# A change to a kernel

A Trainium2 kernel in raw Bass. Each change is traced through the code before it is run; then its result is given, and at the end why.

## The inputs

From the reference program:

~~~python
kernel_name = 'mk_flamingo_gated_d1_seqx_r4_c9df8a'
~~~

The reference program's inputs, by name, type and shape:

~~~text
x: float32 [16, 128, 1024]
ctx_4096: float32 [16, 128, 1024]
g_xattn: float32 [1]
g_ffn: float32 [1]
L0_xattn_Wq: float32 [1024, 1024]
L0_xattn_bq: float32 [1024]
L0_xattn_Wk: float32 [1024, 1024]
L0_xattn_bk: float32 [1024]
L0_xattn_Wv: float32 [1024, 1024]
L0_xattn_bv: float32 [1024]
L0_xattn_interference: float32 [16, 4, 4]
L0_xattn_amp: float32 [1]
L0_xattn_Wo: float32 [1024, 1024]
L0_xattn_bo: float32 [1024]
L0_ffn_W_org: float32 [1024, 1024]
L0_ffn_lora_down: float32 [8, 1024, 64]
L0_ffn_lora_up: float32 [8, 64, 1024]
L0_ffn_lora_keys: float32 [8, 128]
L0_ffn_Wq: float32 [128, 1024]
~~~

## The kernel

This version passes the check below. Parts that the changes do not touch are left out, as marked.

~~~python
from contextlib import ExitStack
import concourse.bass as bass
from concourse import mybir
F32 = mybir.dt.float32
F32R = mybir.dt.float32r
ALU = mybir.AluOpType
ACT = mybir.ActivationFunctionType
AX = mybir.AxisListType
P = 128
EPS = 1e-5
class Job:
    def __init__(self, pe, dve, act=None, reads=0, pe_wait=None, act_wait=None, dve_wait=None,
                 act_pre=None, dve_pre=None, passed=None,
                 alone=False):
        self.pe, self.dve, self.act, self.reads = pe, dve, act, reads
        self.pe_wait, self.act_wait, self.dve_wait = pe_wait, act_wait, dve_wait
        self.act_pre, self.dve_pre, self.passed, self.alone = act_pre, dve_pre, passed, alone
class Line:
    def __init__(self, banks, filled, scaled, emptied):
        self.banks, self.jobs = banks, []
        self.filled, self.scaled, self.emptied = filled, scaled, emptied
    def add(self, job):
        self.jobs.append(job)
        return len(self.jobs)
    def bank(self, n):
        return self.banks[n % len(self.banks)]
    def last_use(self, i):
        return max(n for n, job in enumerate(self.jobs) if job.pe and n % len(self.banks) == i) + 1
    def wait_filled(self, eng, end):
        eng.wait_ge(self.filled, sum(1 for job in self.jobs[:end] if job.pe))
    def run_tensor(self, pe, start=0, end=None):
        ring = len(self.banks)
        for n, job in list(enumerate(self.jobs))[start:end]:
            need = max(n + 1 - ring, job.reads, 0)
            if job.pe:
                if need:
                    pe.wait_ge(self.emptied, need)
                if job.pe_wait:
                    job.pe_wait(pe)
                job.pe(self.bank(n)).then_inc(self.filled, 1)
    def run_scalar(self, act, start=0, end=None):
        for n, job in list(enumerate(self.jobs))[start:end]:
            if job.act_pre:
                job.act_pre(act)
            if job.act:
                if job.pe:
                    self.wait_filled(act, n + 1)
                if job.act_wait:
                    job.act_wait(act)
                job.act(self.bank(n)).then_inc(self.scaled, 1)
    def run_vector(self, dve, start=0, end=None):
        scaled = sum(1 for job in self.jobs[:start] if job.act)
        for n, job in list(enumerate(self.jobs))[start:end]:
            if job.dve_pre:
                job.dve_pre(dve)
            if job.act:
                scaled += 1
                dve.wait_ge(self.scaled, scaled)
            elif job.dve and not job.alone:
                self.wait_filled(dve, n + 1)
            if job.dve_wait:
                job.dve_wait(dve)
            if job.dve:
# ... lines 64 to 70 stand in the diff
    DK = D // (NH * NM)
    HM = NH * NM
    NE, R, _ = lora_up.shape
    NK = w_key.shape[0]
    T = NB * S
    KC = D // P
    GB = 4
    NG = NB // GB
    GT = GB * S
    HALF = 512
    LC = NE * R // P
    STACK = 3 * DK
    ROWS = 2 * STACK
    ALL = ROWS + 2
    OCT = P // DK
    NOCT = HM // OCT
    PAIRS = HM // 2
    assert S == P and OCT == 8 and T % GT == 0
    x_t = x.rearrange("b s d -> (b s) d")
    out_t = out.rearrange("b s d -> (b s) d")
    k_rows = nc.dram_tensor("k_rows", (NB, NOCT, 2, STACK, 4 * P), F32, kind="Internal").ap()
    q_rows = nc.dram_tensor("q_rows", (NB, NOCT, 2, STACK, 4 * P), F32, kind="Internal").ap()
# ... lines 93 to 95 left out
    with top:
        def sem(name):
            return top.enter_context(nc.semaphore(name))
        def sb(name, shape, dt=F32, stack=top):
            return stack.enter_context(nc.sbuf_tensor(name, shape, dt))
        def arriving(name, rows, before=0):
            with ExitStack() as overlaid:
                if before:
                    sb(f"{name}_before", [P, before], stack=overlaid)
                tile = sb(name, [P, rows, D], stack=overlaid)
            return [tile[:, j, :] for j in range(rows)]
        banks = [top.enter_context(nc.psum_tensor(f"bank{i}", [P, HALF], F32)) for i in range(8)]
        ident = sb("ident", [P, P])
# ... lines 109 to 111 left out
        s_const = sem("s_const")
        s_chain = sem("s_chain")
        chain = [0]
        def link(ins):
            chain[0] += 1
            ins.then_inc(s_chain, 1)
            nc.vector.wait_ge(s_chain, chain[0])
        def split_hi(hi, bank_ap, **kw):
            return nc.scalar.activation(hi, bank_ap, ACT.Copy, **kw)
        def split_lo(lo, bank_ap, hi):
            return nc.vector.tensor_tensor(lo, bank_ap, hi.bitcast(F32), ALU.subtract)
# ... lines 123 to 135 left out
        def half_place(place, i, width):
            part = place[:, i * KC // 2:(i + 1) * KC // 2, :]
            return part.rearrange("p a (b c) -> p (a b) c", c=width)
        tin = arriving("tin", 2)
# ... lines 140 to 151 left out
        KQ, EARLY, AHEAD, LATE = 8, 4, 4, 4
        s_kq = [sem(f"s_kq{i}") for i in range(KQ)]
        def load_kq(sp, o, k_tile, q_tile, landed):
# ... lines 155 to 157 left out
            sp.dma_start(k_tile[0:ROWS].rearrange("r p t -> r (p t)").bitcast(F32), k_flat).then_inc(landed, 16)
            for a in range(2):
                rows = slice(a * STACK, (a + 1) * STACK)
                sp.dma_start(q_tile[rows, a].rearrange("r p t -> r (p t)").bitcast(F32), q_flat[rows, :]).then_inc(landed, 16)
# ... lines 162 to 170 left out
        NRAW = 3
        raw = [sb(f"raw{i}", [P, D], F32, proj) for i in range(NRAW)]
        s_raw = [sem(f"s_raw{i}") for i in range(NRAW)]
        amp_col = sb("amp_col", [P, 1], stack=proj)
        s_pairs, s_qmix = sem("s_pairs"), sem("s_qmix")
        s_qraw = [sem(f"s_qraw{i}") for i in range(KC)]
        s_tin = [sem(f"s_tin{i}") for i in range(2)]
        s_third, s_fourth = sem("s_third"), sem("s_fourth")
# ... lines 179 to 183 left out
            key_stage.append(tuple(sb(f"stage_{n}{i}", [P, GT], F32R, proj) for n in ("hi", "lo")))
# ... lines 185 to 187 left out
        flat_out = [v[:].rearrange("p q a d -> p (q a d)") for v in v_out]
# ... lines 189 to 196 left out
        with ExitStack() as st, nc.Block() as block:
            same = sb("same", [P, NM], stack=st)
            @block.sync
            def _(sp):
# ... lines 201 to 210 left out
            def _(pool):
# ... lines 212 to 216 left out
            def _(pe):
# ... lines 218 to 221 left out
            def _(dve):
# ... lines 223 to 230 left out
        class RawRing:
# ... lines 232 to 234 left out
            def take(self, src, ahead=0.5):
                slot, n = self.uses % len(self.tiles), self.uses // len(self.tiles) + 1
                free = self.last.get(slot, 0)
                def load(sp):
                    if free:
                        sp.wait_ge(self.line.emptied, free)
                    elif slot in self.guard:
                        self.guard[slot](sp)
                    dst = self.tiles[slot][0:src.shape[0], 0:src.shape[-1]]
                    sp.dma_start(dst, src).then_inc(self.sems[slot], 16)
# ... lines 245 to 248 left out
            def release(self, slot, end):
                self.last[slot] = end
        def mixed_chunk(line, ring, w, c, w_hi, w_lo, reads=0):
            slot, landed = ring.take(w[c * P:(c + 1) * P, :])
            for half in range(2):
# ... lines 254 to 259 left out
                hi, lo = (w[:, 4 * half:4 * half + 4, :] for w in (w_hi, w_lo))
# ... lines 261 to 263 left out
                end = line.add(Job(
                    pe_fn, lambda bank, hi=hi, lo=lo: split_lo(lo, bank[:].rearrange("p (q r) -> p q r", q=4), hi),
                    act=lambda bank, hi=hi: split_hi(hi, bank[:].rearrange("p (q r) -> p q r", q=4)),
                    pe_wait=ready, reads=reads))
            ring.release(slot, end)
            return end
        def split_chunk(line, ring, src, hi, lo, reads=0):
            slot, landed = ring.take(src)
            tile = ring.tiles[slot]
            def free(eng):
                if reads:
                    line.wait_filled(eng, reads)
                landed(eng)
            end = line.add(Job(None, lambda bank: split_lo(lo, tile[:], hi), act=lambda bank: split_hi(hi, tile[:]),
                               act_wait=free, dve_wait=landed))
            ring.release(slot, end)
            return end
        def transpose_jobs(line, tile, wait, hi, lo, sums=None):
            for half in range(2):
                def pe_fn(bank, half=half):
                    for q in range(4):
                        k = 4 * half + q
                        last = nc.tensor.transpose(bank[:, q * P:(q + 1) * P], tile[:, k * P:(k + 1) * P], ident[:])
                    return last
                part = slice(4 * half, 4 * half + 4)
                flat_hi = hi[:, part, :].rearrange("p a b -> p (a b)")
                flat_lo = lo[:, part, :].rearrange("p a b -> p (a b)")
                def empty(bank, part=part, flat_hi=flat_hi, flat_lo=flat_lo):
                    if sums is not None:
                        nc.vector.tensor_reduce(sums[:, part, :], bank[:].rearrange("p (q s) -> p q s", q=4),
                                                AX.X, ALU.add)
                    return split_lo(flat_lo, bank[:], flat_hi)
                end = line.add(Job(pe_fn, empty, act=lambda bank, flat_hi=flat_hi: split_hi(flat_hi, bank[:]),
                                   pe_wait=wait))
            return end
# ... lines 299 to 304 left out
        class LayerNorm:
            def __init__(self, tag, stack):
# ... lines 307 to 309 left out
                self.s_stat, self.s_root, self.s_done = (sem(f"s_ln_{n}_{tag}") for n in ("stat", "root", "done"))
            def vector_stages(self, n, tile, landed):
                def first_half(dve):
                    if n:
                        dve.wait_ge(self.s_done, n)
                    landed(dve)
                    dve.bn_stats(self.stats[:, 0, :], tile[:, 0:HALF])
                def variance(dve):
                    link(dve.bn_stats(self.stats[:, 1, :], tile[:, HALF:D]))
                    link(dve.bn_aggr(self.mv[:], self.stats[:]))
                    dve.tensor_scalar(self.mv[:, 1:2], self.mv[:, 1:2], EPS, None, ALU.add).then_inc(self.s_stat, 1)
                def inverse(dve):
                    dve.wait_ge(self.s_root, n + 1)
                    inverse_root(dve, self.mv[:, 1:2], self.root[:], self.rstd[:], self.tmp[:])
                def normalise(dve):
                    dve.tensor_scalar(tile[:], tile[:], self.mv[:, 0:1], self.rstd[:, 0:1],
                                      ALU.subtract, ALU.mult).then_inc(self.s_done, 1)
                return first_half, variance, inverse, normalise
            def vector_steps(self, n, tile, landed):
                def pre(dve):
                    for stage in self.vector_stages(n, tile, landed):
                        stage(dve)
                return pre
            def scalar_step(self, n):
                def pre(act):
                    act.wait_ge(self.s_stat, n + 1)
                    act.activation(self.root[:], self.mv[:, 1:2], ACT.Sqrt).then_inc(self.s_root, 1)
                return pre
            def done(self, n):
                return lambda eng: eng.wait_ge(self.s_done, n + 1)
        def run_phase(block, line, plan, stores_end=None, begun=0):
            @block.sync
            def _(sp):
                for _, step in sorted(plan, key=lambda e: e[0]):
# ... lines 344 to 347 left out
            def _(pe):
                line.run_tensor(pe, begun)
            @block.scalar
            def _(act):
                line.run_scalar(act, begun)
            @block.vector
            def _(dve):
                line.run_vector(dve, begun)
        def new_line(tag, banks=banks):
            return Line(banks, sem(f"s_filled_{tag}"), sem(f"s_scaled_{tag}"), sem(f"s_emptied_{tag}"))
        attend = top.enter_context(ExitStack())
        block = attend.enter_context(nc.Block())
        with proj, ExitStack() as st:
# ... lines 361 to 365 left out
            s_vraw = [sem(f"s_vraw{i}") for i in range(KC)]
            value_mixed_at = []
            norm = LayerNorm("x", st)
            query_stage = key_stage + [(t[:, 0:GT].bitcast(F32R), t[:, GT:2 * GT].bitcast(F32R)) for t in wq_own[1:]]
            s_stage = [sem(f"s_stage{i}") for i in range(2)]
            s_qstage = [sem(f"s_qstage{i}") for i in range(4)]
            s_vst = [sem(f"s_vst{i}") for i in range(2)]
            s_cleared = sem("s_cleared")
            line, plan = new_line("a"), []
            project_line = line
            def load_rest(sp):
                with nc.allow_non_contiguous_dma(reason="a few hundred small elements"):
                    for n, (tile, landed) in enumerate(((flat_out[1], s_third), (wq_own[0][:], s_fourth))):
                        sp.dma_start(tile, ctx_cols[2 + n]).then_inc(landed, 16)
                    sp.dma_start(pairs[:].rearrange("p m c a h x -> p (m c a h x)"),
                                 query_mix.partition_broadcast(P)).then_inc(s_pairs, 16)
                    sp.dma_start(graw[:, 0:1], g_xattn.partition_broadcast(P)).then_inc(s_gate, 16)
                    sp.dma_start(graw[:, 1:2], g_ffn.partition_broadcast(P)).then_inc(s_gate, 16)
            plan.append((-1.0, load_rest))
            ring = RawRing(line, plan, raw, s_raw, preloaded=NRAW)
            def x_place(g):
                return (cT_hi, cT_lo) if g % 2 == 0 else (odd_hi, odd_lo)
            def key_place(g):
                return x_place(g + 1)
            VALUE_ORDER = [*range(NB - GB, NB), *range(NB - GB)]
            CTX = NB + NB - GB
# ... lines 392 to 407 stand in the diff
                return tin[slot], lambda eng: eng.wait_ge(s_tin[slot], 16 * use)
            def ctx_jobs(n):
                tile, landed = load_input(n)
                b = n % NB
                to_hi, to_lo = key_place(b // GB) if n < NB else (cT_hi, cT_lo)
                for half in range(2):
                    cols = slice(half * HALF, (half + 1) * HALF)
                    part = slice(4 * half, 4 * half + 4)
                    hi = to_hi[:, b % GB, part, :].rearrange("p a b -> p (a b)")
                    lo = to_lo[:, b % GB, part, :].rearrange("p a b -> p (a b)")
                    def free(act, half=half):
                        if half == 0 and n >= NB:
                            line.wait_filled(act, v_end[(b - GB) % NB])
                        elif half == 0 and b >= 2 * GB:
                            line.wait_filled(act, k_end[b // GB - 2])
                        landed(act)
# ... lines 424 to 436 stand in the diff
                eng.dma_start(
                    scratch[g * GB:(g + 1) * GB, c, a, section * DK:(section + 1) * DK, :].rearrange(
                        "b d (p t) -> (d p) b t", t=P),
                    src[a * 64:(a + 1) * 64, :].rearrange("f (b t) -> f b t", t=P).bitcast(F32)
                ).then_inc(stored, 16)
            def projection_job(weight_end, input_end, second_half, hi_in, lo_in, bias, scratch, c, g, lo_section):
                queries = scratch is q_rows
                tiles, sems = (query_stage, s_qstage) if queries else (key_stage, s_stage)
                count = staged["queries" if queries else "keys"]
                staged["queries" if queries else "keys"] += 1
                slot, use = count % len(tiles), count // len(tiles)
                hi, lo = tiles[slot]
                def moving(k):
                    if second_half and k == KC // 2:
                        nc.tensor.wait_ge(line.emptied, second_half)
                    return hi_in[:, :, k, :], lo_in[:, :, k, :]
                def pe_fn(bank):
                    return three_products(
                        bank[:], lambda k: (w0_hi[:, c, k, :], w0_lo[:, c, k, :]),
                        moving, range(KC))
                def stage_free(act):
                    if use:
                        act.wait_ge(sems[slot], 96 * use)
                    elif queries and slot < 2:
                        act.wait_ge(s_stage[slot], 48 * NG * KC)
                    elif queries:
                        act.wait_ge(line.emptied, wq_end[slot - 1])
                job = Job(
                    pe_fn,
                    lambda bank: nc.vector.scalar_tensor_tensor(
                        out=lo[:], in0=bank[:], scalar=bias, in1=hi[:].bitcast(F32), op0=ALU.add, op1=ALU.subtract),
                    act=lambda bank: nc.scalar.activation(hi[:], bank[:], ACT.Identity, bias=bias),
                    reads=max(input_end, weight_end), act_wait=stage_free)
                end = line.add(job)
                def store(eng):
                    eng.wait_ge(project_line.emptied, end)
                    for section in range(3):
                        for a in range(2):
                            store_rows_of(eng, scratch, (hi, lo), sems[slot], g, c, lo_section, section, a)
                if queries and g == NG - 1 and c >= KC - LATE - 2:
                    last_stores.append(store)
                else:
                    plan.append((end + 0.6, store))
                return job
            def k_job(g, c):
                last = t_end[g * GB + GB - 1]
# ... lines 483 to 489 left out
            def v_job(b, half):
                slot, use = half, VALUE_ORDER.index(b)
                gslot = b % GB
                arrived = t_end[b if b >= NB - GB else NB + b]
                cols = slice(half * HALF, (half + 1) * HALF)
# ... lines 495 to 498 left out
                def empty(bank):
# ... lines 500 to 502 left out
                    for a in range(2):
                        last = nc.vector.tensor_tensor(out[:, :, :, a, a * DK:(a + 1) * DK],
# ... lines 505 to 507 left out
                def stage_free(dve):
                    if use:
                        dve.wait_ge(s_vst[slot], 16 * use)
                job = Job(pe_fn, empty, reads=max(arrived, wv_end[KC - 1]), dve_wait=stage_free)
                end = v_end[b] = line.add(job)
                def store(sp):
                    sp.wait_ge(line.emptied, end)
                    width = PAIRS * 32
                    sp.dma_start(v_pad[b * P:(b + 1) * P, half * width:(half + 1) * width],
                                 v_out[slot][:].rearrange("p q a d -> p (q a d)")).then_inc(s_vst[slot], 16)
# ... lines 518 to 520 left out
            def bias_columns():
                def columns(bank):
# ... lines 523 to 532 left out
                return line.add(Job(columns, take_columns, pe_wait=ready))
            def bias_rows():
                for half in range(2):
# ... lines 536 to 540 left out
                    line.add(Job(row, lambda bank, half=half: nc.vector.tensor_copy(
                        bv_row[:, half * HALF:(half + 1) * HALF], bank[:]), pe_wait=lambda pe: pe.wait_ge(s_spread, 1)))
            wk_end, wv_end, wq_end = {}, {}, {}
# ... lines 544 to 548 left out
            def value_chunk(n):
                def free(act):
                    line.wait_filled(act, k_end[NG - 2])
                    act.wait_ge(s_qmix, value_mixed_at[n])
                wv_end[n] = line.add(Job(
                    None, lambda bank: split_lo(wv_lo[:, n, :], value_raw[n], wv_hi[:, n, :]),
                    act=lambda bank: split_hi(wv_hi[:, n, :], value_raw[n]), act_wait=free))
# ... lines 556 to 569 left out
            for c in range(KC):
                job = k_job(0, c)
                if c == 0:
                    def bias_ready(act, free=job.act_wait):
                        act.wait_ge(line.emptied, columns_end)
                        free(act)
                    job.act_wait = bias_ready
# ... lines 577 to 591 left out
            def load_query(n, free, at):
                def load(sp):
                    free(sp)
                    sp.dma_start(query_tiles[n], wq_cols[n * P:(n + 1) * P, :]).then_inc(s_qraw[n], 16)
                plan.append((at, load))
            for n in range(3):
                load_query(n, lambda sp: sp.wait_ge(line.emptied, t_end[3]), len(line.jobs) + n)
            for n, slot in zip((3, 4, 5), (1, 2, 0)):
                load_query(n, lambda sp, slot=slot: sp.wait_ge(line.emptied, wk_free[slot]), len(line.jobs) + n)
            wk_free = dict(ring.last)
            load_query(6, lambda sp: line.wait_filled(sp, wk_end[KC - 1]), len(line.jobs) + 6)
            def query_chunk(n):
                def free(act):
                    line.wait_filled(act, keys_end)
                    act.wait_ge(s_qmix, mixed_at[n])
                by_chunk = query_tiles[n].rearrange("p (c j) -> p c j", j=P)
                end = wq_end[n] = line.add(Job(
                    None, lambda bank: split_lo(w0_lo[:, :, n, :], by_chunk, w0_hi[:, :, n, :]),
                    act=lambda bank: split_hi(w0_hi[:, :, n, :], by_chunk), act_wait=free))
                if n == 0:
                    load_query(KC - 1, lambda sp: sp.wait_ge(line.emptied, end), end + 0.5)
# ... lines 613 to 615 left out
            def _(pool):
                steps = 0
                def then(ins):
                    nonlocal steps
                    steps += 1
                    ins.then_inc(s_qmix, 1)
                    pool.wait_ge(s_qmix, steps)
                pool.wait_ge(s_bias, 16)
                pool.tensor_copy(spread, bcol[:, 2, :].unsqueeze(2).to_broadcast([P, KC, P])).then_inc(s_spread, 1)
                pool.wait_ge(s_pairs, 16)
                flat = pairs[:].rearrange("p m c a h x -> p (m c a h x)")
                then(pool.tensor_scalar(flat, flat, amp_col[:, 0:1], 0.1, ALU.mult, ALU.mult))
# ... lines 628 to 630 left out
                def mix_columns(tile):
                    for half in range(2):
                        cols = tile[:, half * HALF:(half + 1) * HALF]
                        old = cols.rearrange("p (c a d h x) -> p c a d h x", c=4, a=2, d=DK, h=2)
                        for m in range(4):
                            dst = mixed_part if m else mixed_sum
                            new = dst[:].rearrange("p (c a d h x) -> p c a d h x", c=4, a=2, d=DK, h=2)
                            for a in range(2):
                                last = pool.tensor_tensor(
                                    new[:, :, a, :, :, :].rearrange("p c d h x -> p c d (h x)"),
                                    old[:, :, m % 2, :, :, m // 2].unsqueeze(4).to_broadcast([P, 4, DK, 2, 2]),
                                    pairs[:, m, 4 * half:4 * half + 4, a, :, :].unsqueeze(2).to_broadcast([P, 4, DK, 2, 2]),
                                    ALU.mult)
                            then(last)
                            if m:
                                then(pool.tensor_tensor(mixed_sum[:] if m < 3 else cols, mixed_sum[:], mixed_part[:], ALU.add))
                for n in range(KC):
                    pool.wait_ge(s_vraw[n], 16)
                    mix_columns(value_raw[n])
                    value_mixed_at.append(steps)
                then(pool.tensor_scalar(flat, flat, DK ** -0.5, None, ALU.mult))
                for n in range(KC):
                    pool.wait_ge(s_qraw[n], 16)
                    mix_columns(query_tiles[n])
                    mixed_at.append(steps)
            for g in range(1, NG):
                for c in range(KC):
                    k_job(g, c)
                    if g + 1 < NG:
                        next_inputs(g, c)
                    elif c < KC // 2:
                        value_chunk(2 * c)
                        value_chunk(2 * c + 1)
                k_end[g] = len(line.jobs)
# ... lines 665 to 679 stand in the diff
                eng.wait_ge(s_stage[o % 2], 48 * NG * KC)
                eng.wait_ge(s_qstage[o % 4], 96 * (o // 4 + 1))
            products_of = []
            for g in range(NG):
                for c in range(KC if g + 1 < NG else KC - LATE):
                    job = q_job(g, c)
                    if g + 1 < NG:
# ... lines 687 to 700 stand in the diff
                                dve.memset(q_tile[:].bitcast(F32), 0.0).then_inc(s_cleared, 1)
                            for k_tile in (first_k, second_k, early_k[2], early_k[3]):
                                dve.memset(k_tile[ROWS:ALL].bitcast(F32), 1.0).then_inc(s_cleared, 1)
                        job.dve_pre = zero_queries
                    if g == NG - 1:
                        def load_early(act, o=c):
                            act.wait_ge(s_cleared, 2 * EARLY)
                            first_rows(act, o)
                            load_kq(act, o, (first_k, second_k, early_k[2], early_k[3])[o],
                                    early_q[o] if o else first_q, s_kq[o])
                        job.act_pre = load_early
            run_phase(block, line, plan)
            def projected(eng):
                eng.wait_ge(project_line.emptied, len(project_line.jobs))
                for i in range(2):
                    eng.wait_ge(s_stage[i], 48 * NG * KC)
                    eng.wait_ge(s_vst[i], 16 * NB)
                for i in range(4):
                    eng.wait_ge(s_qstage[i], 24 * NG * KC - 96)
# ... lines 720 to 729 left out
        s_keys = sem("s_keys")
        first_y = yin + [h_tiles[0], raw_d[0]]
        first_stats, first_mv = sb("first_stats", [P, GB, 2, 6]), sb("first_mv", [P, GB, 2])
        first_root, first_rstd, first_tmp = (sb(f"first_{n}", [P, GB]) for n in ("root", "rstd", "tmp"))
        s_fstat, s_froot, s_fdone = (sem(f"s_first_{n}") for n in ("stat", "root", "done"))
        def first_measure(dve, n, tile, landed):
            dve.wait_ge(landed, 16)
            dve.bn_stats(first_stats[:, n, 0, :], tile[:, 0:HALF])
            link(dve.bn_stats(first_stats[:, n, 1, :], tile[:, HALF:D]))
            link(dve.bn_aggr(first_mv[:, n, :], first_stats[:, n, :, :]))
        def first_variances(dve, lo, hi):
            dve.tensor_scalar(first_mv[:, lo:hi, 1], first_mv[:, lo:hi, 1], EPS, None, ALU.add).then_inc(s_fstat, 1)
        def first_roots(act, lo, hi, use):
            act.wait_ge(s_fstat, use)
            act.activation(first_root[:, lo:hi], first_mv[:, lo:hi, 1], ACT.Sqrt).then_inc(s_froot, 1)
        def first_invert(dve, lo, hi, use):
            dve.wait_ge(s_froot, use)
            inverse_root(dve, first_mv[:, lo:hi, 1], first_root[:, lo:hi], first_rstd[:, lo:hi], first_tmp[:, lo:hi])
        def first_normalise(dve, n, tile):
            dve.tensor_scalar(tile[:], tile[:], first_mv[:, n, 0:1], first_rstd[:, n:n + 1],
                              ALU.subtract, ALU.mult).then_inc(s_fdone, 1)
        FIRST_ORDER = (2, 0, 1, 3)
        s_raw_d = [sem(f"s_raw_d{i}") for i in range(2)]
        with ExitStack() as st:
# ... lines 754 to 761 left out
            NS = 6
            part = [sb(f"part{i}", [P, 2, 4, 4], F32, st) for i in range(NS)]
# ... lines 764 to 771 left out
                for n, tiles in (("hi", oT_hi), ("lo", oT_lo)):
# ... lines 773 to 778 left out
            s_first = [sem(f"s_first{i}") for i in range(GB)]
            s_neg = [sem(f"s_neg{i}") for i in range(KQ)]
            s_v = [[sem(f"s_v{i}_{j}") for j in range(2)] for i in range(2)]
            s_xb = [[sem(f"s_xb{i}_{j}") for j in range(2)] for i in range(2)]
            s_x2st = [[sem(f"s_x2st{i}_{j}") for j in range(2)] for i in range(2)]
            s_dn = [sem(f"s_dn{i}") for i in range(2)]
            s_zero = [sem(f"s_zero{i}") for i in range(2)]
            s_wo = [sem(f"s_wo{i}") for i in range(2)]
            s_lproj, s_lhi, s_llo, s_wohi, s_wolo = (sem(n) for n in ("s_lproj", "s_lhi", "s_llo", "s_wohi", "s_wolo"))
            (s_one, s_part, s_fold, s_max, s_nhi, s_nlo, s_two, s_exp, s_pv, s_s0, s_sum, s_o0, s_o, s_turn, s_rec, s_inv,
             s_n, s_ohi, s_olo, s_proj, s_y, s_x2, s_bo, s_bog, s_xbo, s_dhi, s_dlo) = (
                sem(n) for n in ("s_one", "s_part", "s_fold", "s_max", "s_nhi", "s_nlo", "s_two", "s_exp", "s_pv", "s_s0",
# ... lines 791 to 794 left out
            FIRST_V, O_LAG = 4 + LAG, 9
# ... lines 796 to 828 left out
            norm = LayerNorm("y", attend)
# ... lines 830 to 852 left out
            line, plan = new_line("d", one_bank + two_bank + v_bank + o_bank), []
            ring = RawRing(line, plan, arrive, s_arrive, preloaded=1)
# ... lines 855 to 865 left out
            t_end = {}
            ARRIVAL = [g * GB + i for g in range(NG) for i in ((0, 1, 2, 3) if g % 2 == 0 else (3, 0, 1, 2))]
# ... lines 868 to 870 left out
            def y_norm(n, job):
                b, slot, use = ARRIVAL[n], n % 2, (n - GB) // 2
                free = t_end[ARRIVAL[n - 2 if use else n - GB]]
                def load(sp):
                    line.wait_filled(sp, free)
                    sp.dma_start(yin[slot], x_mid[b * P:(b + 1) * P, :]).then_inc(s_yin[slot], 16)
# ... lines 877 to 879 left out
            def y_jobs(n):
                b = ARRIVAL[n]
                at = slot_of(b)
# ... lines 883 to 906 left out
            def key_jobs():
                slot, landed = ring.take(w_key)
# ... lines 909 to 920 left out
                end = line.add(Job(pe_fn, lambda bank: nc.vector.tensor_copy(key_w[:].rearrange("p k e -> p (k e)"),
                                                                             bank[:, 0:KC * NE]),
                                   pe_wait=both, dve_pre=last_sums))
                ring.release(slot, end)
                return end
            def up_chunk(k):
# ... lines 927 to 929 left out
                def landed(eng):
                    eng.wait_ge(s_up[k], 16)
                def free(act):
                    act.wait_ge(line.emptied, ring.last[3 + k])
                    landed(act)
                return line.add(Job(
# ... lines 936 to 938 left out
                    act_wait=free, dve_wait=landed))
# ... lines 940 to 972 left out
            def h_job(g, c, coef_end, stage=None):
# ... lines 974 to 982 left out
                def lo_fn(bank):
                    for i in range(GB):
                        tok = slice(i * P, (i + 1) * P)
                        last = nc.vector.scalar_tensor_tensor(
# ... lines 987 to 1001 left out
            def out_job(n, half, h_end):
                b, slot = OUT_ORDER[n], n % 2
                i, at, cols = b % GB, slot_of(b), slice(half * HALF, (half + 1) * HALF)
# ... lines 1005 to 1017 left out
                part = raw_d[slot][:, cols]
# ... lines 1019 to 1024 left out
                if half == 0:
                    def load(sp):
                        if n < 2:
                            sp.wait_ge(line.emptied, base_end)
                        else:
                            sp.wait_ge(s_ost[slot], 16 * (n // 2))
                        sp.dma_start(raw_d[slot], x_mid[b * P:(b + 1) * P, :]).then_inc(s_xres[slot], 16)
                    plan.append((base_end + 0.1 if n < 2 else out_end[n - 2] + 0.8, load))
                else:
# ... lines 1034 to 1036 left out
                    def store_half(sp, first):
                        part = slice(0, HALF) if first else cols
# ... lines 1039 to 1106 left out
            def _(sp):
# ... lines 1108 to 1175 left out
            def _(pe):
                def project(h, out, c):
                    b, k, slot = h // 2, 4 * (h % 2) + c, h % 2
                    cols = slice(out * HALF, (out + 1) * HALF)
# ... lines 1180 to 1187 left out
                    hi, lo = oT_hi[slot], oT_lo[slot]
# ... lines 1189 to 1279 left out
            def _(act):
# ... lines 1281 to 1285 left out
                def load_v(h, i):
                    b, at = h // 2, h % 2 * D + i * HALF
                    cols = slice(at, at + HALF)
                    act.dma_start(v_place[b % 2][:, cols], v_pad[b * P:(b + 1) * P, cols]).then_inc(s_v[b % 2][h % 2], 16)
                def load_xb(b, out):
                    cols = slice(out * HALF, (out + 1) * HALF)
# ... lines 1292 to 1294 left out
                def store_x2(b, out):
                    cols = slice(out * HALF, (out + 1) * HALF)
# ... lines 1297 to 1302 left out
                for s in range(SLOTS):
# ... lines 1304 to 1341 left out
                    if s in (FIRST_V + 3, FIRST_V + 5, FIRST_V + 9, FIRST_V + 12):
                        done = (FIRST_V + 3, FIRST_V + 5, FIRST_V + 9, FIRST_V + 12).index(s)
# ... lines 1344 to 1378 left out
            def _(dve):
# ... lines 1380 to 1385 left out
                for s in range(SLOTS):
                    if s < OCTS:
                        at = s % NS
# ... lines 1389 to 1423 left out
                    if s == FIRST_V + 2:
                        dve.wait_ge(s_bo, 16)
                        dve.wait_ge(s_g, 1)
                        dve.tensor_scalar(bo_row[:], bo_row[:], gates[:, 0:1], None, ALU.mult).then_inc(s_bog, 1)
# ... lines 1428 to 1450 left out
            def _(pool):
                project_line.wait_filled(pool, len(project_line.jobs))
# ... lines 1453 to 1457 left out
                def add_gated(b, out):
                    cols = slice(out * HALF, (out + 1) * HALF)
                    pool.wait_ge(s_y, 2 * b + out + 1)
                    pool.wait_ge(s_xbo, 2 * b + out + 1)
                    pool.tensor_tensor(xb[b % 2][:, cols], xb[b % 2][:, cols], gated[:], ALU.add).then_inc(s_x2, 1)
                def add_bias(b, out):
                    cols = slice(out * HALF, (out + 1) * HALF)
# ... lines 1465 to 1467 left out
                    pool.tensor_tensor(xb[b % 2][:, cols], xb[b % 2][:, cols], bo_row[:, cols], ALU.add).then_inc(s_xbo, 1)
                for s in range(SLOTS):
                    if s < OCTS:
                        at = s % NS
# ... lines 1472 to 1474 left out
                        pool.tensor_copy(neg[at][0:32], negmax[at][:]).then_inc(s_nhi, 1)
                        pool.wait_ge(s_nhi, s + 1)
                        pool.tensor_tensor(neg[at][32:64], negmax[at][:], neg[at][0:32].bitcast(F32),
                                           ALU.subtract).then_inc(s_nlo, 1)
                        pool.wait_ge(s_nlo, s + 1)
                    for half in range(2):
                        if s - half in WO_SLOTS:
                            i = WO_SLOTS.index(s - half)
                            n, cols = KC - LATE - 1 + i, slice(half * HALF, (half + 1) * HALF)
                            pool.wait_ge(s_wohi, i + 1)
                            pool.tensor_tensor(wo_lo[:, n, cols], wo_raw[WO_TILES[i]][:, cols],
                                               wo_hi[:, n, cols].bitcast(F32), ALU.subtract).then_inc(s_wolo, 1)
                    h = half_at(s, 5)
                    if h is not None:
# ... lines 1489 to 1492 left out
                        pool.tensor_tensor(o_norm[:], raw_o[:], inv[:], ALU.mult).then_inc(s_n, 1)
                    h = half_at(s, 7)
                    if h is not None:
                        pool.wait_ge(s_ohi, h + 1)
                        pool.tensor_tensor(oT_lo[h % 2][:].rearrange("p a b -> p (a b)"), o_norm[:],
                                           oT_hi[h % 2][:].rearrange("p a b -> p (a b)").bitcast(F32),
                                           ALU.subtract).then_inc(s_olo, 1)
# ... lines 1500 to 1507 left out
                    if s == FIRST_V + 4 * (HALVES - 1) + 3:
                        add_bias(NB - 1, 1)
                    n = dn_at(s - 1)
                    if n is not None:
                        pool.wait_ge(s_dhi, n + 1)
                        pool.tensor_tensor(dn_lo[:, n, :], dn_raw[n % 2][:], dn_hi[:, n, :].bitcast(F32),
                                           ALU.subtract).then_inc(s_dlo, 1)
        with attend:
            run_phase(block, line, plan, stores_end, begun=10)
def kernel(**inputs):
    import numpy as np
    import concourse.bacc as bacc
    from concourse.bass_utils import run_bass_kernel_spmd
    given = {name: np.asarray(a) for name, a in inputs.items()}
    def att(name):
        return given["L0_xattn_" + name]
    def ffn(name):
        return given["L0_ffn_" + name]
    batches, rows, d = given["x"].shape
    heads, parts, _ = att("interference").shape
# ... lines 1528 to 1533 stand in the diff
        "wq_cols": att("Wq").T.reshape(d, chunks, 2, -1, 2, 2).transpose(0, 1, 5, 3, 2, 4).reshape(d, d),
        "wk": att("Wk"),
        "wv_cols": att("Wv").T.reshape(d, chunks, 2, -1, 2, 2).transpose(0, 1, 5, 3, 2, 4).reshape(d, d),
        "biases": np.stack([att(n).reshape(chunks, P).T for n in ("bk", "bq", "bv")], 1),
        "interference": np.tile(att("interference").transpose(1, 0, 2), (P // parts, 1, 1)),
        "query_mix": att("interference").reshape(chunks, 2, 2, 2, 2, 2).transpose(2, 3, 0, 5, 1, 4).reshape(-1),
        "amp": att("amp"),
        "wo_rows": att("Wo").T.reshape(heads, -1, parts, d).transpose(0, 2, 1, 3).reshape(d, d),
        "bo": att("bo"),
        "w_org_rows": ffn("W_org").T,
        "down_rows": ffn("lora_down").transpose(1, 0, 2).reshape(d, -1),
        "lora_up": ffn("lora_up"),
        "keys_cols": ffn("lora_keys").T,
        "w_key": ffn("Wq"),
    }
    nc = bacc.Bacc("TRN2", target_bir_lowering=False, num_devices=1, dynamic_dma_scratch_size=1024)
    arrays, args = {}, []
    for name, laid_out in laid.items():
        a = np.ascontiguousarray(laid_out)
        arrays[f"in_{name}"] = a
        args.append(nc.dram_tensor(f"in_{name}", a.shape, mybir.dt.from_np(a.dtype), kind="ExternalInput").ap())
    args.append(nc.dram_tensor("out_x", given["x"].shape, F32, kind="ExternalOutput").ap())
    build(nc, *args)
    r = run_bass_kernel_spmd(nc, [arrays], core_ids=[0])
    return r.results[0]["out_x"]
~~~

## The check

Each version is built for the chip and then run in the instruction-level simulator with its race detector on. The run must end, and the outputs must be finite and agree with the reference within bounds. A version can fail by a data race, a semaphore race, a deadlock, NaN or inf, wrong values, a read of memory that it has not written, or a refusal by the build. The simulator fills memory that was never written with NaN and refuses most reads of bytes that still belong to an earlier tile.

## Change 1, to the kernel above

~~~diff
--- before.py
+++ after.py
@@ -64,7 +64,7 @@
                 job.dve(self.bank(n)).then_inc(self.emptied, 1)
             else:
                 job.passed(dve).then_inc(self.emptied, 1)
-def build(nc, x, ctx_cols, g_xattn, g_ffn, wq_cols, wk, wv_cols, biases, interference, query_mix, amp, wo_rows, bo,
+def build(nc, x, x_cols, ctx_cols, g_xattn, g_ffn, wq_cols, wk, wv_cols, biases, interference, query_mix, amp, wo_rows, bo,
           w_org_rows, down_rows, lora_up, keys_cols, w_key, out):
     NB, S, D = x.shape
     _, NH, NM = interference.shape
@@ -392,16 +392,13 @@
             t_end, v_end, k_end = {}, {}, {}
             def load_input(n):
                 slot, free = n % 2, t_end.get(n - 2, 0)
-                src = ctx_cols[n % NB] if n < CTX else x_t[(n - CTX) * P:(n - CTX + 1) * P, :]
+                src = ctx_cols[n % NB]
                 if n in (2, 3):
                     tile, third = (flat_out[1], s_third) if n == 2 else (wq_own[0][:], s_fourth)
                     return tile, lambda eng: eng.wait_ge(third, 16)
                 use = n // 2 + (n < 2)
                 def load(sp):
-                    if n - 2 < CTX:
-                        sp.wait_ge(line.emptied, free)
-                    else:
-                        line.wait_filled(sp, free)
+                    sp.wait_ge(line.emptied, free)
                     sp.dma_start(tin[slot], src).then_inc(s_tin[slot], 16)
                 if n >= 2:
                     plan.append((free - 0.5, load))
@@ -424,13 +421,89 @@
                     t_end[n] = line.add(Job(
                         None, lambda bank, lo=lo, hi=hi, cols=cols: split_lo(lo, tile[:, cols], hi),
                         act=lambda bank, hi=hi, cols=cols: split_hi(hi, tile[:, cols]), act_wait=free, dve_wait=landed))
+            ones = raw[1][:, 0:P]
+            diagonals = [raw[1][:, (1 + 2 * i) * P:(3 + 2 * i) * P] for i in range(2)]
+            norm_at, spread_end = {}, {}
+            s_xrow = [sem(f"s_xrow{i}") for i in range(2)]
+            s_xcol = [sem(f"s_xcol{i}") for i in range(4)]
+            def load_row_tile(b):
+                slot = b % 2 if b >= GB else 0
+                use = sum(1 for o in range(b + 1) if (o % 2 if o >= GB else 0) == slot)
+                if b == 0:
+                    at = t_end[CTX - 2]
+                elif b == GB + 1:
+                    at = t_end[CTX + GB - 1]
+                else:
+                    at = norm_at[b - 1 if b <= GB else b - 2]
+                def load(sp):
+                    if b in (0, GB + 1):
+                        sp.wait_ge(line.emptied, at)
+                    else:
+                        sp.wait_ge(norm.s_stat, b if b <= GB else b - 1)
+                    sp.dma_start(tin[slot], x_t[b * P:(b + 1) * P, :]).then_inc(s_xrow[slot], 16)
+                plan.append((at - 0.5, load))
+                return tin[slot], lambda eng: eng.wait_ge(s_xrow[slot], 16 * use)
+            def load_col_tile(b):
+                slot = b % 2 if b < GB else 2 + b % 2
+                use = b // 2 + 1 if b < GB else (b - GB) // 2 + 1
+                tile = (raw[2][:], tin[1], flat_out[0], flat_out[1])[slot]
+                if b in (GB, GB + 1):
+                    at = norm_at[b]
+                elif b == 0:
+                    at = wq_end[4]
+                elif b == 1:
+                    at = t_end[CTX - 1]
+                else:
+                    at = t_end[CTX + b - 2]
+                def load(sp):
+                    if b in (GB, GB + 1):
+                        sp.wait_ge(s_vst[b % 2], 16 * NB)
+                    else:
+                        sp.wait_ge(line.emptied, at)
+                    sp.dma_start(tile, x_cols[b]).then_inc(s_xcol[slot], 16)
+                plan.append((at - 0.4, load))
+                return tile, lambda eng: eng.wait_ge(s_xcol[slot], 16 * use)
             def x_norm(b, job):
-                n = CTX + b
-                job.dve_pre = norm.vector_steps(b, *load_input(n))
+                tile, landed = load_row_tile(b)
+                norm_at[b] = len(line.jobs)
+                def steps(dve):
+                    if b == 0:
+                        link(dve.memset(ones, 1.0))
+                    first_half, variance, inverse, _ = norm.vector_stages(b, tile, landed)
+                    first_half(dve)
+                    variance(dve)
+                    inverse(dve)
+                    link(dve.tensor_scalar(diagonals[b % 2][:, 0:P], ident[:], norm.mv[:, 0:1], None, ALU.mult))
+                    dve.tensor_scalar(diagonals[b % 2][:, P:2 * P], ident[:], norm.rstd[:, 0:1], None,
+                                      ALU.mult).then_inc(norm.s_done, 1)
+                job.dve_pre = steps
                 job.act_pre = norm.scalar_step(b)
-            def x_jobs(b):
-                hi, lo = x_place(b // GB)
-                t_end[CTX + b] = transpose_jobs(line, tin[b % 2], norm.done(b), hi[:, b % GB, :, :], lo[:, b % GB, :, :])
+            def x_spread(b):
+                tile, landed = load_col_tile(b)
+                columns = tile.rearrange("p (k t) -> p k t", t=P)
+                def normalise(bank):
+                    def over_chunks(part):
+                        return bank[:, part * P:(part + 1) * P].unsqueeze(1).to_broadcast([P, KC, P])
+                    link(nc.vector.tensor_tensor(columns, columns, over_chunks(0), ALU.subtract))
+                    return nc.vector.tensor_tensor(columns, columns, over_chunks(1), ALU.mult)
+                spread_end[b] = line.add(Job(
+                    lambda bank: nc.tensor.matmul(bank[:, 0:2 * P], ones, diagonals[b % 2], start=True, stop=True),
+                    normalise, pe_wait=norm.done(b), dve_wait=landed))
+                return tile
+            def x_split(b, tile):
+                to_hi, to_lo = x_place(b // GB)
+                for half in range(2):
+                    cols = slice(half * HALF, (half + 1) * HALF)
+                    part = slice(4 * half, 4 * half + 4)
+                    hi = to_hi[:, b % GB, part, :].rearrange("p a b -> p (a b)")
+                    lo = to_lo[:, b % GB, part, :].rearrange("p a b -> p (a b)")
+                    def free(act):
+                        if b < GB:
+                            line.wait_filled(act, v_end[VALUE_ORDER[NB - GB + b]])
+                        act.wait_ge(line.emptied, spread_end[b])
+                    t_end[CTX + b] = line.add(Job(
+                        None, lambda bank, lo=lo, hi=hi, cols=cols: split_lo(lo, tile[:, cols], hi),
+                        act=lambda bank, hi=hi, cols=cols: split_hi(hi, tile[:, cols]), act_wait=free))
             staged, last_stores = {"keys": 0, "queries": 0}, []
             def store_rows_of(eng, scratch, stage, stored, g, c, lo_section, section, a):
                 src = stage[1] if section == lo_section else stage[0]
@@ -665,15 +738,18 @@
             keys_end = len(line.jobs)
             for j, b in enumerate(VALUE_ORDER):
                 v_job(b, 0)
-                if j >= NB - GB:
-                    x_norm(j - NB + GB, line.jobs[-1])
                 if 6 <= j < 6 + KC:
                     query_chunk(j - 6)
+                if j >= NB - GB:
+                    tile = x_spread(j - NB + GB)
                 v_job(b, 1)
+                if NB - GB - 1 <= j < NB - 1:
+                    x_norm(j - NB + GB + 1, line.jobs[-1])
                 if j < NB - GB:
                     ctx_jobs(NB + j)
                 else:
-                    x_jobs(j - NB + GB)
+                    x_split(j - NB + GB, tile)
+            ring.release(2, t_end[CTX + GB - 2])
             def wo_chunk(c, previous):
                 split_chunk(line, ring, wo_rows[c * P:(c + 1) * P, :], rows_hi[:, c, :], rows_lo[:, c, :], reads=previous)
             def first_rows(eng, o):
@@ -687,14 +763,16 @@
                         if c in (0, 2, 4, 5):
                             x_norm((g + 1) * GB + (0, 2, 4, 5).index(c), job)
                         if c in (1, 3, 5, 6):
-                            x_jobs((g + 1) * GB + (1, 3, 5, 6).index(c))
+                            b = (g + 1) * GB + (1, 3, 5, 6).index(c)
+                            x_split(b, x_spread(b))
+                            if b == NB - 1:
+                                ring.release(1, spread_end[b])
                     else:
                         products_of.append(len(line.jobs))
                         if c:
                             wo_chunk(c - 1, products_of[c - 1])
                     if (g, c) == (NG - 1, 0):
                         def zero_queries(dve):
-                            line.wait_filled(dve, t_end[CTX + NB - 1])
                             for i in range(2):
                                 dve.wait_ge(s_vst[i], 16 * NB)
                             for q_tile in (first_q, early_q[1], early_q[2], early_q[3]):
@@ -1528,6 +1606,7 @@
     chunks = d // P
     laid = {
         "x": given["x"],
+        "x_cols": given["x"].reshape(batches, rows, chunks, P).transpose(0, 3, 2, 1).reshape(batches, P, d),
         "ctx_cols": given["ctx_4096"].reshape(batches, rows, chunks, P).transpose(0, 3, 2, 1).reshape(batches, P, d),
         "g_xattn": given["g_xattn"],
         "g_ffn": given["g_ffn"],
~~~

### Trace

1. The hunks in order.
 - `build` gains `x_cols`.
 - `load_input` serves only context tiles, always under `sp.wait_ge(line.emptied, free)`.
 - New views in `raw[1]` (`ones`, `diagonals`); new semaphores `s_xrow[2]`, `s_xcol[4]`; new row loads into `tin`; new column loads into `raw[2]`, `tin[1]`, `flat_out[0]`, `flat_out[1]`.
 - `x_norm` now writes two diagonals. `x_spread` multiplies them by `ones` into one bank and normalises the columns on VectorE. `x_split` replaces the transposes.
 - The value loop reorders norm, spread and split, and `ring.release(2, ...)` is added.
 - The query loop does the same with `ring.release(1, ...)`; `zero_queries` loses one `wait_filled`.
 - The host supplies `"x_cols"`, second in `laid`.

2. Constants. `OCT == 8` gives DK = 16. With D = 1024, KC = 8 and `flat_out` is PAIRS*32 = 1024 wide. `query_chunk(j - 6)` must reach 7, so NB is at least 14; NB = 16 fits, with NG = 4 and CTX = 28. `laid` places `x_cols` after `x`, as the signature does. The layout [b, P, chunk, row] flattened to D is that of `ctx_cols`, so `"p (k t) -> p k t"` is right.

3. Row tiles. Who last read `tin[0]` before b=0? Context inputs end at n=27, so n=26 is the last in slot 0, and the load waits on `emptied` for `t_end[26]`. For b=1..4 the slot is 0, use 2..5, and the wait is `s_stat >= b`. b=5: slot 1, use 1, waits for `t_end[31]`, the last read of `tin[1]` as column tile 3. b=6: slot 0, use 6, `s_stat >= 5`, norm 4. b=7: slot 1, use 2, `s_stat >= 6`. b=15: slot 1, `s_stat >= 14`, norm 13. Does `s_stat` cover both `bn_stats` reads? The second is linked and the increment follows on the strict VectorE queue. Each refill is ordered after the last reader.

4. Column tiles. b=0: `raw[2]`, after `wq_end[4]`; `load_query` pairs query 4 with slot 2, so this is its reader. b=1: `tin[1]` after `t_end[27]`. b=2 and 3 wait for splits 0 and 1. b=4 and 5 use `flat_out` and wait `s_vst[b % 2] >= 16*NB`; each half stores 16 times, giving 256. b=6: `t_end[CTX+4]`; b=15: `t_end[CTX+13]`. The uses are 1 and 2 for b<4, then 1..6 up to b=15. Every refill follows a completed use of the tile and of its semaphore.

5. Can the sync queue block itself? Entries run by key. Column 4 has key `norm_at[4] - 0.4`; `norm_at[4]` is query job (0,0), three jobs after the last value job. The line that queues the value stores is left out; a key just above `end`, as for projection stores, comes first. Row 6 at `norm_at[4] - 0.5` waits for `s_stat` 5, which needs row 4 (key `norm_at[3] - 0.5`) and earlier jobs only; column 4 is first needed two jobs later. Row 1 at `norm_at[0] - 0.5` needs row 0, keyed `t_end[26] - 0.5`. No printed cycle appears.

6. `raw[1]`. `ones` covers columns 0:128, diagonals 128:384 and 384:640. The memset runs in norm 0 at j=11, after `query_chunk(3)` at j=9, whose VectorE job followed ScalarE through `s_scaled`. The memset is linked. The first diagonal is linked; the second carries `s_done`. TensorE waits `norm.done(b)`, so it sees all three. Could norm b+2 overwrite a diagonal being read? At c=5 norm 7 is queued before spread 6, but it writes diagonal 1, whose reader, spread 5, was already awaited by VectorE at c=3. Closed by the parity and the `filled` wait.

7. `inverse_root` is left out. Its old successor read `rstd` at once; the new one reads `mv[:, 0:1]` first, then waits in `link`, so `rstd` is complete before its use. `mv` is rewritten only after `s_done` and after the square root, awaited by `s_root`.

8. Spread and normalise. The matmul is fp32, K = 128, M = 128, N = 256: 1 KiB of one bank, with `start=True`. Each output row receives the means then the inverse roots by token, since the off-diagonals are zero. The subtract has one PSUM input and one SBUF input. The Trainium skill's PSUM page allows at most one PSUM tensor input on VectorE, and this keeps to it. The subtract is linked before the multiply, a same-engine dependency which the VectorE page says needs a semaphore. The bank is guarded by `emptied >= n + 1 - 8`.

9. Split. ScalarE waits `emptied >= spread_end[b]`, so the multiply has landed; VectorE's `split_lo` waits on `s_scaled`, inheriting that. Destination reuse: for b<4, the place held context 8+b, and `free` waits for the second half of that value job. Group 1 goes to odd, last used by the value matmuls as `wv_hi`, all before spread 4. Group 2 goes to `cT` after every `q_job(0, *)`; group 3 goes to odd after `q_job(1, *)`. Two consecutive jobs per tile keep the `end - 1`, `end` shape of the transposes.

10. ScalarE and VectorE waits. At j=12, ScalarE meets query chunk 6, the root for norm 1, then split 0. VectorE needs spread 0, norm 1 with that root, then split 0. Neither engine waits on a later item of the other.

11. Is `norm` rebound to "y" before `steps` runs? `load_input` uses `line` the same way, and `line` is later rebound to "d", while `project_line` serves stores kept for later. `run_phase` therefore has to emit its streams at once, with `norm` still "x".

12. The removed wait protected `tin` read by transposes. TensorE no longer reads `tin`. `zero_queries` follows split 15 on VectorE, which has awaited every earlier TensorE and ScalarE job; the last row and `flat_out` reads are finished. `ring.release(2, t_end[30])` names split 2, the last use of `raw[2]`; `ring.release(1, spread_end[15])` names the last matmul reading `raw[1]`. Both precede the first `wo_chunk` take.

13. No buffer is added, and six semaphores are; the full semaphore total cannot be formed. The riskiest new access is the column DMA into `flat_out` while value stores may still read it, closed by `sp.wait_ge(s_vst[b % 2], 16 * NB)`. No fault follows from the printed lines, so a pass is expected, with unprinted store keys as the remaining doubt.

Verdict before the run: it passes the check (chance of passing: 85 in 100).

### Result

The version failed with a data race.

~~~text
RaceCondition: Single-core race (core 0)
WRITE(early_k2) without proper synchronization with prior op READ(v_out1) which is DVE instruction #474, but this WRITE is only synchronized with DVE instructions through #473.
Prior Instruction I-5360 : DVE TensorTensor wait:S[s_scaled_a]>=174 out=[dt.float32r@place_b_set+7168:[[8192, 128], [1, 512]]] in=[dt.float32@v_out1_set:[[1024, 128], [1, 512]], dt.float32@place_b_set+3072:[[8192, 128], [1, 512]]] op=AluOpType.subtract  update:S[s_emptied_a]++1
Current Instruction I-5373 : DVE Memset out=[dt.float32@early_k2_set+49152:[[512, 2], [1, 512]]] mode=Const constant=1065353216  update:S[s_cleared]++1
~~~

## Trying a fix

The current write is a VectorE memset in `zero_queries`, of the rows `k_tile[ROWS:ALL]` of `early_k2`; the prior read, VectorE instruction #474, is the `split_lo` in `x_split` that reads 512 columns of `v_out1` from column 0, so the first half of split 15. The message shows the two names sharing bytes. `flat_out[1]` became a column tile with the change. The ScalarE wait on `spread_end[15]` tells VectorE, through `s_scaled`, only that the spread has finished, hence #473. Queue order completes neither half of the split. The deleted `wait_filled` counted TensorE work and would not cover it either. The repair must supply completion of VectorE's own last split before any clearing: `line.emptied` at `t_end[CTX + NB - 1]`, once ahead of all eight memsets. No other printed place shows the slip.

~~~diff
--- before.py
+++ after.py
@@ -774,4 +774,5 @@
                     if (g, c) == (NG - 1, 0):
                         def zero_queries(dve):
+                            dve.wait_ge(line.emptied, t_end[CTX + NB - 1])
                             for i in range(2):
                                 dve.wait_ge(s_vst[i], 16 * NB)
~~~

The wait covers both halves of split 15 and every earlier VectorE job before the first memset. It cannot block on itself: `t_end[CTX + NB - 1]` precedes `q_job(2, 7)` and `q_job(3, 0)` in the same queue, and each job increments `emptied` once. No space or semaphore is added. The remaining risk is a fault the stop hid, in the `wo_rows` loads over `raw[1]` and `raw[2]`, in left-out lines or in the values; the printed waits look sound, so a pass is likely. Chance of passing: 85 in 100.

The patched version passed the check.

The run confirms that waiting on `line.emptied` through `t_end[CTX + NB - 1]` removes the race and that the changed kernel passes the check; the patched version was not run on a chip. The patch cures the fault and keeps the whole change. No run tested a wait placed lower, just before the key-tile memsets, and no other printed place needs mending.

## Why change 1 failed

The rule that decides the case comes from the message: queue order alone does not order a VectorE write after an earlier VectorE read. Before the change, the last printed reader of `flat_out[1]` was the value store, which the `s_vst` waits cover.

On a chip, harm is unlikely: the second split, the last query job of group 2 and the query memsets come between, and the Trainium skill's VectorE page measures stale data for an unwaited read after a write, removed by one intervening VectorE instruction. Not run on a chip.

The trace in hindsight. Step 12 went wrong: "`zero_queries` follows split 15 on VectorE, which has awaited every earlier TensorE and ScalarE job; the last row and `flat_out` reads are finished." It awaited the other engines but assumed that VectorE's own reads count as finished by queue order. Yet steps 7 and 8 credited `link` for same-engine reads after writes, and this write after a read on the same engine needed a wait too.

Step 4 had placed tile 15 in the `flat_out` group, and `zero_queries` waits for `s_vst` before its memsets, which hints that those tiles overlay the value outputs. Listing the last readers of `flat_out[1]` would have shown `split_lo`, with no later wait before the memset that covers it. Step 13 named the column load into `flat_out`; the risk was the memset after it, and the patched version differs by one wait there.

To carry over. When a change gives a buffer a new last reader, check every later overwrite of those bytes, overlaid tiles included, for a semaphore wait or an explicit drain that covers that reader, even when reader and overwriter are both on VectorE.
